# A change to a kernel

A Trainium2 kernel in raw Bass. Each change is traced through the code before it is run; then its result is given, and at the end why.

## The inputs

From the reference program:

~~~python
kernel_name = 'mk_adj_resnorm_d2_adj_64_ac3c1c'
~~~

The reference program's inputs, by name, type and shape:

~~~text
x: float32 [4096, 64]
adj: float32 [4096, 4096]
L0_gnn_W1: float32 [64, 64]
L0_gnn_wih1: float32 [192, 64]
L0_gnn_whh1: float32 [192, 64]
L0_gnn_bih1: float32 [192]
L0_gnn_bhh1: float32 [192]
L0_gnn_W2: float32 [64, 64]
L0_gnn_wih2: float32 [192, 64]
L0_gnn_whh2: float32 [192, 64]
L0_gnn_bih2: float32 [192]
L0_gnn_bhh2: float32 [192]
L1_gnn_weight: float32 [64, 64]
L1_gnn_bias: float32 [64]
~~~

## The kernel

This version passes the check below. Parts that the changes do not touch are left out, as marked.

~~~python
from contextlib import ExitStack
import concourse.bass as bass
from concourse import mybir
F32 = mybir.dt.float32
BF16 = mybir.dt.bfloat16
F16 = mybir.dt.float16
U8 = mybir.dt.uint8
U16 = mybir.dt.uint16
I32 = mybir.dt.int32
U32 = mybir.dt.uint32
ALU = mybir.AluOpType
ACT = mybir.ActivationFunctionType
AX_X = mybir.AxisListType.X
P = 128
N = 4096
D = 64
CW = 512
NCH = N // CW
KT = CW // P
NT = N // P
NP = NT // 2
PW = 2 * CW
SLOTS = 8
NEIGH = 100
GUARD = NT // 2
EDGE_BIT = 7
CODE_ZERO = (1 << EDGE_BIT) + GUARD
CODE_SHIFT = 27
EXP_ONE = 1 << 23
EPS = 1e-5
SET_POOL = 12
BLK = KT * CW
GATES, SIG, TT, TANH, NEWH, RELU, NODE, TO_MID = 1, 2, 3, 4, 5, 6, 7, 8
SUM_A, SUM_B, SUM_C, FOLD, TO_BF, COUNT, START = 7, 11, 15, 1, 3, 5, 6
SQUARE, NORM, SPLIT, CENTER = 8, 9, 14, 15
BLOCKS = {0: 0, 2: 1, 4: 2, 6: 3, 8: 4, 10: 5, 12: 6, 13: 7}
EXPANDS = {1: 2, 3: 3, 5: 4, 7: 5, 9: 6, 11: 7}
CHAIN = {2: 3, 6: 2, 10: 1, 12: 0}
CHAIN_FIRST = {7: (0, 3), 8: (0, 2), 9: (0, 1), 10: (0, 0), 11: (1, 3), 12: (1, 2), 13: (1, 1),
               14: (1, 0)}
LAST_ACT = [(7, 0), (7, 1), (7, 2), (7, 3), (7, 4), (7, 6)]
LAST_DVE = [(6, 7), (6, 0), (6, 1), (6, 2), (6, 3), (6, 5), (6, 4), (6, 6), (7, 5), (7, 7)]
LAST_ACT_STEPS, LAST_DVE_STEPS = [13, 15], [1, 2, 4, 6, 8, 10, 12, 13]
AT_RZ, AT_N, AT_W2, AT_WT = 0, 2 * P, 4 * P, 4 * P + D
AT_BI, AT_BH, AT_BN = AT_WT + D, AT_WT + D + 2, AT_WT + D + 4
CONSTS = AT_BN + 2
BY_ACT = 4
def chain_step(j, k):
    return 4 * j + (3 - k) + 1 + (j > 3)
def build(nc, adj_t, x_t, x_pairs, w1, consts, bias, out, h_dram):
    with ExitStack() as ctx:
        def sb(name, shape, dt):
            return ctx.enter_context(nc.sbuf_tensor(name, shape, dt))
        def sem(name):
            return ctx.enter_context(nc.semaphore(name))
# ... lines 56 to 61 left out
        s_mid = sb("s_mid", [P, NT * D], F32)
# ... lines 63 to 65 left out
        run = [sb(f"run{i}", [P, N], U8) for i in range(2)]
        s_bf = sb("s_bf", [P, CW], BF16)
        mx = sb("mx", [P, CW], F32)
        m_high_t = sb("m_high_t", [P, CW], F32)
        m_high = m_high_t[0:D, :]
        t_n = m_high_t[D:P, :]
        rz = sb("rz", [P, CW], F32)
        n_g = sb("n_t", [P, CW], F32)[D:P, :]
        h_c = sb("h_c", [P, CW], F32)
        sq = sb("sq", [P, KT, D], F32)
        x1s = sb("x1s", [P, KT, 2, D], F32)
        x1, sup_f = x1s[:, :, 0, :], x1s[:, :, 1, :]
# ... lines 78 to 83 left out
        const = sb("const", [P, CONSTS], F32)
        w_rz = [const[:, AT_RZ + i * P:AT_RZ + (i + 1) * P] for i in range(2)]
        w_n = [const[:, AT_N + i * P:AT_N + (i + 1) * P] for i in range(2)]
        w_2 = const[:, AT_W2:AT_W2 + D]
        w_t = const[:, AT_WT:AT_WT + D]
        b_i, b_h, b_n = [const[:, at:at + 2] for at in (AT_BI, AT_BH, AT_BN)]
        w_1 = sb("w_1", [P, P], F32)
        b_rz = sb("b_rz", [P, 2], F32)
        ones_f = sb("ones_f", [D, P], F32)
        w_max = sb("w_max", [P, 4], F32)
        unscale = sb("unscale", [P, 1], F32)
        centre_s = sb("centre_s", [P, D], F32)
        w_s = sb("w_s", [D, D], F32)
        bias_b = sb("bias_b", [P, KT, D], F32)
        ident2 = sb("ident2", [P, D], F32)
        to_x1s = sb("to_x1s", [P, 2 * D], F32)
        centre, to_sup = to_x1s[:, 0:D], to_x1s[:, D:2 * D]
        tri = sb("tri", [P, P], BF16)
        code_bias = sb("code_bias", [P, 1], F32)
        m_acc = [ctx.enter_context(nc.psum_tensor(f"m_acc{i}", [P, CW], F32)) for i in range(2)]
        rz_ps, n_ps = [ctx.enter_context(nc.psum_tensor(name, [P, CW], F32))
                       for name in ("rz_ps", "n_ps")]
        node_ps = rz_ps
        out_ps = [ctx.enter_context(nc.psum_tensor(f"out{i}", [P, CW], F32)) for i in range(4)]
        count_ps, spare_ps = out_ps[0:2], out_ps[3]
        end_ps = out_ps + [m_acc[0], m_acc[1], n_ps, rz_ps]
        def block(j, i):
            at = ((NCH - 1 - j) * NCH + NCH - 1 - i) * BLK
            return codes[:, at:at + BLK]
        def edges(c, b, first, n):
            at = (c * NCH + b) * BLK + first * CW
            return codes[:, at:at + n * CW]
        def quads(b, first, n):
            return codes[:, :].bitcast(U16).rearrange(
                "p (c b e) -> p c b e", c=NCH, b=NCH)[:, first:first + n, b, :]
        def tile_edges(c, k, dt):
            at = c * NCH * BLK
            return codes[:, at:at + NCH * BLK].bitcast(dt).rearrange(
                "p (b k i) -> p b k i", b=NCH, k=KT)[:, :, k, :]
        def running(n, dt):
            return run[n % 2][:, :].bitcast(dt).rearrange("p (b i) -> p b i", b=NCH)
        def acc(i):
            return block(0, i).bitcast(F32)
        def acc_part(i, part):
            return acc(i).rearrange("p (t h d) -> p t h d", h=2, d=D)[:, :, part, :]
# ... lines 129 to 132 left out
        def halves(ps):
            return ps[:, :].rearrange("p (k h d) -> p k h d", h=2, d=D)
# ... lines 135 to 138 left out
        s_bf_made, count_done, start_made = sem("s_bf_made"), sem("count_done"), sem("start_made")
        run_made, codes_made = sem("run_made"), sem("codes_made")
        xw_done, xw_copied = sem("xw_done"), sem("xw_copied")
        high_copied, m_ready = sem("high_copied"), sem("m_ready")
        state_in, rz_done, gates_done = sem("state_in"), sem("rz_done"), sem("gates_done")
        rz_made = sem("rz_made")
        t_made, n_made, d_made, h_made = sem("t_made"), sem("n_made"), sem("d_made"), sem("h_made")
        h_stored, node_done, s_mid_made = sem("h_stored"), sem("node_done"), sem("s_mid_made")
        x_c_in, sq_made, sums_of_sq = sem("x_c_in"), sem("sq_made"), sem("sums_of_sq")
# ... lines 148 to 157 left out
        set_pool, set_dve, scale_made = sem("set_pool"), sem("set_dve"), sem("scale_made")
        w_max_made, bound_done = sem("w_max_made"), sem("bound_done")
        w_s_done, w_s_made, to_sup_done = sem("w_s_done"), sem("w_s_made"), sem("to_sup_done")
        to_sup_made = sem("to_sup_made")
        blk = ctx.enter_context(nc.Block())
        @blk.sync
        def _(sp):
            def load_x(c):
                at = slice(c * 2 * P, (c + 1) * 2 * P)
                sp.dma_start(x_sb[:, at], x_pairs[:, at]).then_inc(x_in[c], 16)
            def state(g, src):
                if g > 0:
                    sp.wait_ge(d_made, 3 * (g - 1) + 1)
                sp.dma_start(mx[D:P, :], src).then_inc(state_in, 16)
            def chunk(g):
                s = g - NCH
                ch = g if s < 0 else NCH - 1 - s
                for q in range(NP):
                    n = g * NP + q
                    if n >= SLOTS:
                        sp.wait_ge(pair_used, n - SLOTS + 1)
                        if n - SLOTS < NCH * NP:
                            sp.wait_ge(mask_made, n - SLOTS + 1)
                    if q == NP - 1:
                        if s < 0:
                            state(g, x_t[:, bass.ts(ch, CW)])
                        else:
                            sp.wait_ge(h_stored, 16 * NCH)
                            state(g, h_dram[:, bass.ts(ch, CW)])
                            if s > 0:
                                sp.wait_ge(node_done, g)
                            sp.dma_start(h_c[0:D, :], x_t[:, bass.ts(ch, CW)]).then_inc(x_c_in, 16)
                    sp.dma_start(stream[:, n % SLOTS, :], adj_t[ch, q])\
                        .then_inc(adj_in[n % SLOTS], 16)
                    if g == 0 and q % 2 == 0 and q < NP - 2:
                        load_x(q // 2 + 1)
                    if g == 0 and q == 4:
                        sp.dma_start(const[:, :], consts).then_inc(consts_loaded, 16)
                        sp.dma_start(bias_b[:, :, :], bias).then_inc(consts_loaded, 16)
            sp.dma_start(w_1[:, :], w1).then_inc(w1_in, 16)
            load_x(0)
            for g in range(2 * NCH):
# ... lines 200 to 209 left out
        def _(pe):
# ... lines 211 to 231 left out
            def count(b):
# ... lines 233 to 235 left out
                nc.tensor.matmul(count_ps[b % 2][:, :], tri[:, :], s_bf[:, :],
                                 start=True, stop=True).then_inc(count_done, 1)
            def gates(g):
                layer = g // NCH
                pe.wait_ge(m_ready, g + 1)
                pe.wait_ge(state_in, 16 * (g + 1))
                if g > 0:
                    pe.wait_ge(h_made, g)
                    if layer == 0 or g == NCH:
                        pe.wait_ge(s_mid_made, g)
                    else:
                        pe.wait_ge(x1_made, g - NCH)
                nc.tensor.matmul(rz_ps[:, :], w_rz[layer], mx[:, :], start=True, stop=True)\
                    .then_inc(rz_done, 1)
                nc.tensor.matmul(n_ps[:, :], w_n[layer], mx[:, :], start=True, stop=True)\
                    .then_inc(gates_done, 1)
            def node(g):
                layer = g // NCH
                pe.wait_ge(h_made, g + 1)
                if layer:
                    pe.wait_ge(x_c_in, 16 * (g - NCH + 1))
                    pe.wait_ge(to_sup_made, 1)
                lo, rhs = (0, to_x1s) if layer else (D, w_2)
                n = 2 * D if layer else D
                for k in range(KT):
                    last = nc.tensor.matmul(node_ps[:, k * n:(k + 1) * n],
                                            h_c[lo:P, k * P:(k + 1) * P], rhs[lo:P, :],
                                            start=True, stop=True)
                last.then_inc(node_done, 1)
            def share(to, w, start, stop):
                for t in range(KT):
                    for k in range(KT):
                        last = nc.tensor.matmul(to[:, t * P:(t + 1) * P],
                                                w[:, k * CW + t * P:k * CW + (t + 1) * P],
                                                sup[:, k, :, :], start=start and t + k == 0,
                                                stop=stop and t + k == 2 * KT - 2)
                return last
# ... lines 273 to 322 left out
            def pass2(s):
                g = NCH + s
                for q in range(NP):
                    if s >= 2 and q in BLOCKS:
                        product_block(s - 2, BLOCKS[q])
                    if q == 0:
                        pe.wait_ge(m_ready, g - 1)
                        if s == 0:
                            pe.wait_ge(s_mid_made, NCH - 1)
                    if s == 0 and q == NP - KT // 2:
                        pe.wait_ge(s_mid_made, NCH)
                    product(g, q, s_mid)
                    if q == GATES:
                        gates(g - 1)
                    if s == 0 and q == COUNT:
                        count(NCH - 1)
                    if q == NODE:
                        node(g - 1)
# ... lines 341 to 356 left out
            pe.wait_ge(sums_of_sq, NCH)
            last_block(j, 6, end_ps[6], True, False).then_inc(held_done, 1)
            pe.wait_ge(sup_made, NCH)
            for i in range(NCH):
                last_block(NCH - 1, i, end_ps[i], i == NCH - 1, True).then_inc(block_done, 1)
        @blk.scalar
        def _(act):
            def high(g):
                act.wait_ge(pair_used, (g + 1) * NP)
                if g > 0:
                    act.wait_ge(m_ready, g)
                nc.scalar.activation(m_high, m_acc[g % 2][D:P, :], ACT.Copy)\
                    .then_inc(high_copied, 1)
            def to_bf(b):
                act.wait_ge(sum_made, 6 * (b + 1))
                if b > 0:
                    act.wait_ge(count_done, b)
                nc.scalar.activation(s_bf[:, :], sums[:, 0:CW // 2].bitcast(U8), ACT.Copy)\
                    .then_inc(s_bf_made, 1)
            def sigmoids(g):
                layer = g // NCH
                act.wait_ge(rz_done, g + 1)
                if g > 0:
                    act.wait_ge(d_made, 3 * g)
                nc.scalar.activation(rz[:, :], rz_ps[:, :], ACT.Sigmoid,
                                     bias=b_rz[:, layer:layer + 1]).then_inc(rz_made, 1)
            def tanh(g):
                layer = g // NCH
                act.wait_ge(t_made, 2 * (g + 1))
                nc.scalar.activation(n_g, t_n, ACT.Tanh,
                                     bias=b_n[D:P, layer:layer + 1]).then_inc(n_made, 1)
            def relu(g):
                act.wait_ge(d_made, 3 * (g + 1))
                if g > 0:
                    act.wait_ge(node_done, g)
                    act.wait_ge(h_stored, 16 * min(g, NCH))
                nc.scalar.activation(h_c[D:P, :], t_n, ACT.Relu).then_inc(h_made, 1)
                if g < NCH:
                    act.wait_ge(h_made, g + 1)
                    act.dma_start(h_dram[:, bass.ts(g, CW)], h_c[D:P, :]).then_inc(h_stored, 16)
            def square(s):
                act.wait_ge(node_done, NCH + s + 1)
                if s > 0:
                    act.wait_ge(sums_of_sq, s)
                nc.scalar.activation(sq[:, :, :], halves(node_ps)[:, :, 0, :], ACT.Square)\
                    .then_inc(sq_made, 1)
            def split_high(s):
                act.wait_ge(x1_made, s + 1)
                if s == NCH - 1:
                    act.wait_ge(held_done, 1)
                elif s > 0:
                    act.wait_ge(block_done, s * NCH)
                nc.scalar.activation(sup[:, :, 0, :], sup_f, ACT.Copy).then_inc(sup_high, 1)
# ... lines 410 to 416 left out
            def expand_last(n):
                j, i = LAST_ACT[n]
                act.wait_ge(codes_made, 4 * (j + 1))
                nc.scalar.activation(last_w(j, i).bitcast(U16), block(j, i), ACT.Relu,
                                     bias=code_bias[:, :], scale=float(P)).then_inc(last_by_act, 1)
# ... lines 422 to 432 left out
                        tanh(b - 1)
                    if q == RELU:
                        relu(b - 1)
            def pass2(s):
                g = NCH + s - 1
                for q in range(NP):
                    if q == 0:
                        high(g)
                    if q == SIG:
                        sigmoids(g)
                    if s == 0 and q == TO_BF:
                        to_bf(NCH - 1)
                    if q == TANH:
                        tanh(g)
                    if q == RELU:
                        relu(g)
                    if s >= 1:
                        if q == SQUARE:
                            square(s - 1)
                        if q == SPLIT:
                            split_high(s - 1)
                    if s >= 2 and q in EXPANDS:
                        expand(s - 2, EXPANDS[q])
                    if 1 <= s < NCH - 1 and q == NP - 1:
                        expand(s - 1, 0)
                        expand(s - 1, 1)
                    if s == NCH - 1 and q in LAST_ACT_STEPS:
                        expand_last(LAST_ACT_STEPS.index(q))
# ... lines 461 to 465 left out
            expand_last(2)
            tanh(g)
            expand_last(3)
            relu(g)
            square(NCH - 1)
            expand_last(4)
            split_high(NCH - 1)
            expand_last(5)
            for i in range(NCH):
                act.wait_ge(y_made, i + 1)
                nc.scalar.activation(ysq[:, i], y[:, i], ACT.Square).then_inc(sq_made, 1)
                b = i - 3
                if 0 <= b < BY_ACT:
                    act.wait_ge(rstd_made, NCH + b + 1)
                    for k in range(KT):
                        last = nc.scalar.activation(o_n[:, b, k, :], y[:, b, k, :],
                                                    ACT.Copy, scale=rstd[:, b, k:k + 1])
                    last.then_inc(o_by_act, 1)
        @blk.gpsimd
        def _(pool):
            nc.gpsimd.memset(ident2[:, :], 0.0).then_inc(set_pool, 1)
            nc.gpsimd.memset(tri[:, :], -1.0).then_inc(set_pool, 1)
            nc.gpsimd.memset(code_bias[:, :], -float(P * CODE_ZERO)).then_inc(set_pool, 1)
            nc.gpsimd.memset(mhalf[:, :], -0.5).then_inc(set_pool, 1)
            nc.gpsimd.memset(centre, -1.0 / D).then_inc(set_pool, 1)
            nc.gpsimd.memset(stat[:, :, :], 0.0).then_inc(set_pool, 1)
            nc.gpsimd.memset(ones_f[:, :], 1.0).then_inc(set_pool, 1)
            pool.wait_ge(set_pool, 7)
            nc.gpsimd.affine_select(out=ident2[:, :], in_=ident2[:, :], compare_op=ALU.not_equal,
                                    fill=1.0, base=0, pattern=[[-1, D]],
                                    channel_multiplier=1).then_inc(set_pool, 2)
            nc.gpsimd.affine_select(out=tri[:, :], in_=tri[:, :], compare_op=ALU.is_gt, fill=0.0,
                                    base=0, pattern=[[-1, P]], channel_multiplier=1)\
                .then_inc(set_pool, 1)
            pool.wait_ge(set_pool, 10)
            nc.gpsimd.affine_select(out=ident2[:, :], in_=ident2[:, :], compare_op=ALU.not_equal,
                                    fill=1.0, base=-D, pattern=[[-1, D]],
                                    channel_multiplier=1).then_inc(set_pool, 2)
            def to_rstd(c, r):
                pool.wait_ge(var_made, c + 1)
                nc.gpsimd.tensor_tensor(rstd[:, r, :], var[:, r, :], mhalf[:, :], ALU.pow)\
                    .then_inc(rstd_made, 1)
            def add_bias(c):
                pool.wait_ge(x1_made, c + 1)
                if c > 0:
                    pool.wait_ge(x1b_made, c)
                nc.gpsimd.tensor_tensor(xb[:, :, :], x1, bias_b[:, :, :], ALU.add)\
                    .then_inc(xb_made, 1)
# ... lines 514 to 525 left out
        def _(dve):
            def xw_copy(c):
                dve.wait_ge(xw_done, c + 1)
                at = s_in[:, c * KT * D:(c + 1) * KT * D]
                nc.vector.tensor_copy(
                    at.rearrange("p (h k d) -> p k h d", h=2, k=2),
                    (rz_ps, n_ps)[c % 2][:, 0:KT * D].rearrange("p (k h d) -> p k h d", h=2, k=2))\
                    .then_inc(xw_copied, 1)
# ... lines 534 to 537 left out
            def constants():
                dve.wait_ge(bound_done, 1)
                nc.vector.tensor_scalar(w_max[:, 1:2], spare_ps[:, 0:1], 2.0 ** -100, None,
                                        ALU.max).then_inc(set_dve, 1)
                dve.wait_ge(set_dve, 1)
                nc.vector.tensor_scalar(w_max[:, 2:3].bitcast(I32), w_max[:, 1:2].bitcast(I32),
                                        0x7F800000, None, ALU.bitwise_and).then_inc(set_dve, 1)
                nc.vector.tensor_tensor(b_rz[:, :], b_i, b_h, ALU.add)\
                    .then_inc(set_dve, 1)
                dve.wait_ge(set_dve, 2)
                nc.vector.tensor_scalar(w_max[:, 3:4].bitcast(I32), w_max[:, 2:3].bitcast(I32),
                                        -1.0, 254.0 * EXP_ONE, ALU.mult, ALU.add)\
                    .then_inc(set_dve, 1)
                dve.wait_ge(set_pool, SET_POOL)
                nc.vector.tensor_tensor(centre, centre, ident2[:, :], ALU.add)\
                    .then_inc(set_dve, 1)
                dve.wait_ge(set_dve, 5)
                nc.vector.tensor_scalar(centre_s[:, :], centre, w_max[:, 3:4], 2.0 ** 7,
                                        ALU.mult, ALU.mult).then_inc(scale_made, 1)
                nc.vector.tensor_scalar(unscale[:, :], w_max[:, 2:3], 2.0 ** (CODE_SHIFT - 7),
                                        None, ALU.mult).then_inc(set_dve, 1)
            def mask(b, q):
                n = b * NP + q
                dve.wait_ge(adj_in[n % SLOTS], 16 * (n // SLOTS + 1))
                nc.vector.tensor_scalar(edges(q // 2, b, 2 * (q % 2), 2), stream[:, n % SLOTS, :],
                                        0.0, None, ALU.not_equal).then_inc(mask_made, 1)
            def sum_quads(b, part):
                to = sums.rearrange("p (c e) -> p c e", c=2)
                dve.wait_ge(mask_made, b * NP + 8 + 4 * part)
                if part == 0:
                    dve.wait_ge(xw_done, 4)
# ... lines 569 to 571 left out
                else:
                    dve.wait_ge(sum_made, 6 * b + part)
                    left, right = to, quads(b, 2 + 2 * part, 2)
                nc.vector.tensor_tensor(to, left, right, ALU.add).then_inc(sum_made, 1)
            def fold_sums(b):
                for step, n in enumerate((2 * CW, CW, CW // 2)):
                    dve.wait_ge(sum_made, 6 * b + 3 + step)
                    nc.vector.tensor_tensor(sums[:, 0:n], sums[:, 0:n], sums[:, n:2 * n], ALU.add)\
                        .then_inc(sum_made, 1)
            def start_run(b):
                dve.wait_ge(count_done, b + 1)
                nc.vector.tensor_scalar(run[0][:, bass.ts(b, CW)], count_ps[b % 2][:, :],
                                        -float(NEIGH), float(NEIGH + GUARD), ALU.max, ALU.add)\
                    .then_inc(start_made, 1)
            def chain(j, k):
                c, n = NCH - 1 - j, chain_step(j, k) - 1
                if n == 0:
                    dve.wait_ge(start_made, NCH)
                else:
                    dve.wait_ge(run_made, n)
                    dve.wait_ge(codes_made, 4 * j + 3 - k)
                if (j, k) != (NCH - 1, 0):
                    nc.vector.tensor_tensor(running(n + 1, U16), running(n, U16),
                                            tile_edges(c, k, U16), ALU.subtract)\
                        .then_inc(run_made, 1)
                    dve.wait_ge(run_made, n + 1)
                at = tile_edges(c, k, U32)
                nc.vector.scalar_tensor_tensor(at, at, EDGE_BIT, running(n, U32),
                                               ALU.logical_shift_left, ALU.bitwise_or)\
                    .then_inc(codes_made, 1)
                if (j, k) == (3, 0):
                    dve.wait_ge(codes_made, 16)
                    nc.vector.tensor_scalar(run[(n + 2) % 2][:, :], run[(n + 1) % 2][:, :],
                                            float(GUARD), None, ALU.max).then_inc(run_made, 1)
            def combine(g):
                dve.wait_ge(pair_used, (g + 1) * NP)
                dve.wait_ge(high_copied, g + 1)
                if g > 0:
                    dve.wait_ge(gates_done, g)
                nc.vector.tensor_tensor(mx[0:D, :], m_acc[g % 2][0:D, :], m_high, ALU.add)\
                    .then_inc(m_ready, 1)
            def n_input(g):
                layer = g // NCH
                dve.wait_ge(rz_made, g + 1)
                dve.wait_ge(gates_done, g + 1)
                if g > 0:
                    dve.wait_ge(h_made, g)
                nc.vector.scalar_tensor_tensor(t_n, n_ps[0:D, :], b_n[0:D, layer:layer + 1],
                                               rz[0:D, :], ALU.add, ALU.mult).then_inc(t_made, 1)
                dve.wait_ge(t_made, 2 * g + 1)
                nc.vector.tensor_tensor(t_n, t_n, n_ps[D:P, :], ALU.add).then_inc(t_made, 1)
            def new_h(g):
                dve.wait_ge(n_made, g + 1)
                nc.vector.tensor_tensor(t_n, mx[D:P, :], n_g, ALU.subtract).then_inc(d_made, 1)
                dve.wait_ge(d_made, 3 * g + 1)
                nc.vector.tensor_tensor(t_n, t_n, rz[D:P, :], ALU.mult).then_inc(d_made, 1)
                dve.wait_ge(d_made, 3 * g + 2)
                nc.vector.tensor_tensor(t_n, t_n, n_g, ALU.add).then_inc(d_made, 1)
            def to_s_mid(c):
                dve.wait_ge(node_done, c + 1)
                nc.vector.tensor_copy(s_mid[:, bass.ts(c, KT * D)], node_ps[:, 0:KT * D])\
                    .then_inc(s_mid_made, 1)
            xw_copy(0)
            for b in range(NCH):
                for q in range(NP):
# ... lines 637 to 647 left out
                    if b > 0:
# ... lines 649 to 651 left out
                            n_input(b - 1)
                        if q == NEWH:
                            new_h(b - 1)
                        if q == START:
                            start_run(b - 1)
                        if q == TO_MID:
                            to_s_mid(b - 1)
                    if b == 1 and q == 9:
                        dve.wait_ge(w_s_done, 1)
                        nc.vector.tensor_copy(w_s[:, :], spare_ps[0:D, 0:D]).then_inc(w_s_made, 1)
                    if b == 1 and q == 13:
                        dve.wait_ge(to_sup_done, 1)
                        nc.vector.tensor_copy(to_sup, spare_ps[:, D:2 * D])\
                            .then_inc(to_sup_made, 1)
            def sum_squares(n, r, src):
                dve.wait_ge(sq_made, n + 1)
                nc.vector.tensor_reduce(stat[:, r, :], src, AX_X, ALU.add).then_inc(sums_of_sq, 1)
            def add_eps(n, r):
                dve.wait_ge(sums_of_sq, n + 1)
                nc.vector.tensor_scalar(var[:, r, :], stat[:, r, :], 1.0 / D, EPS,
                                        ALU.mult, ALU.add).then_inc(var_made, 1)
            def make_x1s():
                nc.vector.tensor_tensor(x1s[:, :, :, :].rearrange("p k h d -> p k (h d)"),
# ... lines 675 to 677 left out
            def variance(s):
                sum_squares(s, 0, sq[:, :, :])
                add_eps(s, 0)
# ... lines 681 to 702 left out
            def expand_last(n):
                j, i = LAST_DVE[n]
                if n == 0:
                    dve.wait_ge(wexp_made, 5 * NCH)
                dve.wait_ge(codes_made, 4 * (j + 1))
                nc.vector.tensor_scalar(last_w(j, i).bitcast(U16), block(j, i), float(P),
                                        -float(P * CODE_ZERO), ALU.mult, ALU.add)\
                    .then_inc(last_by_dve, 1)
# ... lines 711 to 719 left out
            def pass2(s):
                g = NCH + s - 1
                for q in range(NP):
                    if q == 0:
                        combine(g)
                    if s == 0 and q == FOLD:
                        fold_sums(NCH - 1)
                    if q == TT:
                        n_input(g)
                    if q == NEWH:
                        new_h(g)
                    if s == 0 and q == START:
                        start_run(NCH - 1)
                    if s == 0 and q == TO_MID:
                        to_s_mid(NCH - 1)
                    if s >= 1:
                        if q == NORM:
                            variance(s - 1)
                        if q == NORM + 1:
                            norm(s - 1)
                        if q == SPLIT:
                            split_low(s - 1)
                        if q == CENTER:
                            centre_x1b(s - 1)
                    if s == 0 and q in CHAIN_FIRST:
                        chain(*CHAIN_FIRST[q])
                    if 0 < s < NCH - 1 and q in CHAIN:
                        chain(s + 1, CHAIN[q])
                    if s >= 2 and q in BLOCKS:
                        accumulate(s - 2, BLOCKS[q])
                    if s == NCH - 1 and q in LAST_DVE_STEPS:
                        expand_last(LAST_DVE_STEPS.index(q))
            for s in range(NCH):
                pass2(s)
            def x1b_nodes(i):
                return x1b[:, i * KT * D:(i + 1) * KT * D].rearrange("p (k d) -> p k d", d=D)
            def base(i):
                dve.wait_ge(parts_summed, i + 1)
                dve.wait_ge(x1b_made, i + 1)
                nc.vector.scalar_tensor_tensor(x1b_nodes(i), acc_part(i, 0), unscale[:, 0:1],
                                               x1b_nodes(i), ALU.mult, ALU.add)\
                    .then_inc(base_made, 1)
# ... lines 762 to 767 left out
            n_input(g)
            expand_last(8)
            new_h(g)
            expand_last(9)
            base(1)
            base(2)
            base(3)
# ... lines 775 to 780 left out
            centre_x1b(NCH - 1)
            def end_part(i, part):
                return halves(end_ps[i])[:, :, part, :]
            def scale_out(i):
# ... lines 785 to 810 left out
def kernel(x, adj, L0_gnn_W1, L0_gnn_wih1, L0_gnn_whh1, L0_gnn_bih1, L0_gnn_bhh1, L0_gnn_W2,
# ... lines 812 to 819 left out
    consts = np.zeros((P, CONSTS), np.float32)
    for i, (wih, whh, bi, bh) in enumerate((
# ... lines 822 to 825 left out
        consts[D:P, AT_RZ + i * P:AT_RZ + (i + 1) * P] = whh_t[:, 0:P]
        consts[0:D, AT_N + i * P + D:AT_N + (i + 1) * P] = wih_t[:, P:3 * D]
        consts[D:P, AT_N + i * P:AT_N + i * P + D] = whh_t[:, P:3 * D]
        consts[:, AT_BI + i], consts[:, AT_BH + i] = bi[0:P], bh[0:P]
        consts[0:D, AT_BN + i], consts[D:P, AT_BN + i] = bh[P:3 * D], bi[P:3 * D]
    consts[D:P, AT_W2:AT_W2 + D] = L0_gnn_W2
    consts[0:D, AT_WT:AT_WT + D] = np.asarray(L1_gnn_weight).T
    w1 = np.zeros((P, P), np.float32)
    w1[0:D, 0:D] = w1[D:P, D:P] = L0_gnn_W1
# ... lines 835 to 844 left out
    aps = {name: nc.dram_tensor(f"in_{name}", a.shape, mybir.dt.from_np(a.dtype),
                                kind="ExternalInput").ap() for name, a in arrays.items()}
    out = nc.dram_tensor("out_nodes", (N, D), F32, kind="ExternalOutput").ap()
    h_dram = nc.dram_tensor("h_dram", (D, N), F32, kind="Internal").ap()
    aps["bias"] = aps["bias"].unsqueeze(1).to_broadcast([P, KT, D])
    build(nc, out=out.rearrange("(p c k) d -> c p k d", k=KT, p=P), h_dram=h_dram, **aps)
    r = run_bass_kernel_spmd(nc, [{f"in_{name}": a for name, a in arrays.items()}], core_ids=[0])
    return r.results[0]["out_nodes"]
~~~

## The check

Each version is built for the chip and then run in the instruction-level simulator with its race detector on. The run must end, and the outputs must be finite and agree with the reference within bounds. A version can fail by a data race, a semaphore race, a deadlock, NaN or inf, wrong values, a read of memory that it has not written, or a refusal by the build. The simulator fills memory that was never written with NaN and refuses most reads of bytes that still belong to an earlier tile. The race detector takes semaphore waits and drains, with what follows from them, as order. Queue order serves between TensorE's matmuls and transposes, except in the row-tile case below; on another engine it does not order a compute instruction's write after an earlier compute instruction's read, whatever the distance. It also counts as data races, when nothing orders them, two engines on one PSUM bank and 32-partition quadrant, reads included; two matmuls from different row tiles of one tiling mode into one bank and quadrant; and two Pool instructions in which different Q7 cores both read or both write the same 16 partitions, the cores being counted from each operand's start partition. A wait on an engine's compute instruction covers its earlier compute instructions. Most reads of SBUF or PSUM bytes last written under another tensor's name are refused, padding included.

## Change 1, to the kernel above

~~~diff
--- before.py
+++ after.py
@@ -28,7 +28,8 @@
 CODE_SHIFT = 27
 EXP_ONE = 1 << 23
 EPS = 1e-5
-SET_POOL = 12
+SET_POOL = 14
+HW = CW // 2
 BLK = KT * CW
 GATES, SIG, TT, TANH, NEWH, RELU, NODE, TO_MID = 1, 2, 3, 4, 5, 6, 7, 8
 SUM_A, SUM_B, SUM_C, FOLD, TO_BF, COUNT, START = 7, 11, 15, 1, 3, 5, 6
@@ -41,9 +42,9 @@
 LAST_ACT = [(7, 0), (7, 1), (7, 2), (7, 3), (7, 4), (7, 6)]
 LAST_DVE = [(6, 7), (6, 0), (6, 1), (6, 2), (6, 3), (6, 5), (6, 4), (6, 6), (7, 5), (7, 7)]
 LAST_ACT_STEPS, LAST_DVE_STEPS = [13, 15], [1, 2, 4, 6, 8, 10, 12, 13]
-AT_RZ, AT_N, AT_W2, AT_WT = 0, 2 * P, 4 * P, 4 * P + D
-AT_BI, AT_BH, AT_BN = AT_WT + D, AT_WT + D + 2, AT_WT + D + 4
-CONSTS = AT_BN + 2
+AT_RZ, AT_N, AT_W2, AT_WT = 0, 2 * P, 4 * P, 5 * P
+AT_BI, AT_BH, AT_BNI, AT_BNH = AT_WT + D, AT_WT + D + 4, AT_WT + D + 8, AT_WT + D + 10
+CONSTS = AT_BNH + 2
 BY_ACT = 4
 def chain_step(j, k):
     return 4 * j + (3 - k) + 1 + (j > 3)
@@ -66,12 +67,14 @@
         run = [sb(f"run{i}", [P, N], U8) for i in range(2)]
         s_bf = sb("s_bf", [P, CW], BF16)
         mx = sb("mx", [P, CW], F32)
-        m_high_t = sb("m_high_t", [P, CW], F32)
-        m_high = m_high_t[0:D, :]
-        t_n = m_high_t[D:P, :]
+        m_high = sb("m_high", [D, CW], F32)
+        t_n = sb("t_n", [P, HW], F32)
         rz = sb("rz", [P, CW], F32)
-        n_g = sb("n_t", [P, CW], F32)[D:P, :]
-        h_c = sb("h_c", [P, CW], F32)
+        r_g, z_g = rz[:, 0:HW], rz[:, HW:CW]
+        n_g = sb("n_g", [P, HW], F32)
+        xh = sb("xh", [P, HW], F32)
+        x_res = sb("x_res", [P, HW], F32)
+        h_c = sb("h_c", [P, HW], F32)
         sq = sb("sq", [P, KT, D], F32)
         x1s = sb("x1s", [P, KT, 2, D], F32)
         x1, sup_f = x1s[:, :, 0, :], x1s[:, :, 1, :]
@@ -84,11 +87,12 @@
         const = sb("const", [P, CONSTS], F32)
         w_rz = [const[:, AT_RZ + i * P:AT_RZ + (i + 1) * P] for i in range(2)]
         w_n = [const[:, AT_N + i * P:AT_N + (i + 1) * P] for i in range(2)]
-        w_2 = const[:, AT_W2:AT_W2 + D]
+        w_2 = const[:, AT_W2:AT_W2 + P]
         w_t = const[:, AT_WT:AT_WT + D]
-        b_i, b_h, b_n = [const[:, at:at + 2] for at in (AT_BI, AT_BH, AT_BN)]
+        b_i, b_h = const[:, AT_BI:AT_BI + 4], const[:, AT_BH:AT_BH + 4]
+        b_ni, b_nh = const[:, AT_BNI:AT_BNI + 2], const[:, AT_BNH:AT_BNH + 2]
         w_1 = sb("w_1", [P, P], F32)
-        b_rz = sb("b_rz", [P, 2], F32)
+        b_rz = sb("b_rz", [P, 4], F32)
         ones_f = sb("ones_f", [D, P], F32)
         w_max = sb("w_max", [P, 4], F32)
         unscale = sb("unscale", [P, 1], F32)
@@ -96,10 +100,11 @@
         w_s = sb("w_s", [D, D], F32)
         bias_b = sb("bias_b", [P, KT, D], F32)
         ident2 = sb("ident2", [P, D], F32)
-        to_x1s = sb("to_x1s", [P, 2 * D], F32)
-        centre, to_sup = to_x1s[:, 0:D], to_x1s[:, D:2 * D]
+        to_x1s = sb("to_x1s", [P, 2 * P], F32)
+        centre = sb("centre", [P, D], F32)
         tri = sb("tri", [P, P], BF16)
         code_bias = sb("code_bias", [P, 1], F32)
+        start_bias = sb("start_bias", [P, 1], F32)
         m_acc = [ctx.enter_context(nc.psum_tensor(f"m_acc{i}", [P, CW], F32)) for i in range(2)]
         rz_ps, n_ps = [ctx.enter_context(nc.psum_tensor(name, [P, CW], F32))
                        for name in ("rz_ps", "n_ps")]
@@ -141,6 +146,7 @@
         xw_done, xw_copied = sem("xw_done"), sem("xw_copied")
         high_copied, m_ready = sem("high_copied"), sem("m_ready")
         state_in, rz_done, gates_done = sem("state_in"), sem("rz_done"), sem("gates_done")
+        xh_in, guarded = sem("xh_in"), sem("guarded")
         rz_made = sem("rz_made")
         t_made, n_made, d_made, h_made = sem("t_made"), sem("n_made"), sem("d_made"), sem("h_made")
         h_stored, node_done, s_mid_made = sem("h_stored"), sem("node_done"), sem("s_mid_made")
@@ -165,10 +171,11 @@
             def load_x(c):
                 at = slice(c * 2 * P, (c + 1) * 2 * P)
                 sp.dma_start(x_sb[:, at], x_pairs[:, at]).then_inc(x_in[c], 16)
-            def state(g, src):
+            def state(g, src, src_h):
                 if g > 0:
                     sp.wait_ge(d_made, 3 * (g - 1) + 1)
                 sp.dma_start(mx[D:P, :], src).then_inc(state_in, 16)
+                sp.dma_start(xh[:, :], src_h).then_inc(xh_in, 16)
             def chunk(g):
                 s = g - NCH
                 ch = g if s < 0 else NCH - 1 - s
@@ -180,13 +187,14 @@
                             sp.wait_ge(mask_made, n - SLOTS + 1)
                     if q == NP - 1:
                         if s < 0:
-                            state(g, x_t[:, bass.ts(ch, CW)])
+                            state(g, x_t[:, bass.ts(ch, CW)], x_pairs[:, bass.ts(ch, HW)])
                         else:
                             sp.wait_ge(h_stored, 16 * NCH)
-                            state(g, h_dram[:, bass.ts(ch, CW)])
+                            state(g, h_dram[ch].rearrange("(e d) w -> d e w", e=2), h_dram[ch])
                             if s > 0:
-                                sp.wait_ge(node_done, g)
-                            sp.dma_start(h_c[0:D, :], x_t[:, bass.ts(ch, CW)]).then_inc(x_c_in, 16)
+                                sp.wait_ge(h_made, g)
+                            sp.dma_start(x_res[:, :], x_pairs[:, bass.ts(ch, HW)])\
+                                .then_inc(x_c_in, 16)
                     sp.dma_start(stream[:, n % SLOTS, :], adj_t[ch, q])\
                         .then_inc(adj_in[n % SLOTS], 16)
                     if g == 0 and q % 2 == 0 and q < NP - 2:
@@ -245,21 +253,24 @@
                         pe.wait_ge(s_mid_made, g)
                     else:
                         pe.wait_ge(x1_made, g - NCH)
-                nc.tensor.matmul(rz_ps[:, :], w_rz[layer], mx[:, :], start=True, stop=True)\
-                    .then_inc(rz_done, 1)
-                nc.tensor.matmul(n_ps[:, :], w_n[layer], mx[:, :], start=True, stop=True)\
-                    .then_inc(gates_done, 1)
+                for to, w, done in ((rz_ps, w_rz[layer], rz_done), (n_ps, w_n[layer], gates_done)):
+                    for part in range(2):
+                        for e in range(2):
+                            last = nc.tensor.matmul(to[e * D:(e + 1) * D, bass.ts(part, HW)],
+                                                    w[:, part * D:(part + 1) * D],
+                                                    mx[:, e * HW:(e + 1) * HW],
+                                                    start=True, stop=True)
+                        if part:
+                            last.then_inc(done, 1)
             def node(g):
                 layer = g // NCH
                 pe.wait_ge(h_made, g + 1)
                 if layer:
-                    pe.wait_ge(x_c_in, 16 * (g - NCH + 1))
-                    pe.wait_ge(to_sup_made, 1)
-                lo, rhs = (0, to_x1s) if layer else (D, w_2)
-                n = 2 * D if layer else D
-                for k in range(KT):
-                    last = nc.tensor.matmul(node_ps[:, k * n:(k + 1) * n],
-                                            h_c[lo:P, k * P:(k + 1) * P], rhs[lo:P, :],
+                    pe.wait_ge(to_sup_made, 4)
+                rhs, n = (to_x1s, 2 * D) if layer else (w_2, D)
+                to = node_ps[:, 0:KT * n].rearrange("p (e k n) -> p k e n", e=2, n=n)
+                for k in range(2):
+                    last = nc.tensor.matmul(to[:, k], h_c[:, k * P:(k + 1) * P], rhs[:, :],
                                             start=True, stop=True)
                 last.then_inc(node_done, 1)
             def share(to, w, start, stop):
@@ -365,7 +376,7 @@
                 act.wait_ge(pair_used, (g + 1) * NP)
                 if g > 0:
                     act.wait_ge(m_ready, g)
-                nc.scalar.activation(m_high, m_acc[g % 2][D:P, :], ACT.Copy)\
+                nc.scalar.activation(m_high[:, :], m_acc[g % 2][D:P, :], ACT.Copy)\
                     .then_inc(high_copied, 1)
             def to_bf(b):
                 act.wait_ge(sum_made, 6 * (b + 1))
@@ -375,25 +386,35 @@
                     .then_inc(s_bf_made, 1)
             def sigmoids(g):
                 layer = g // NCH
-                act.wait_ge(rz_done, g + 1)
-                if g > 0:
-                    act.wait_ge(d_made, 3 * g)
-                nc.scalar.activation(rz[:, :], rz_ps[:, :], ACT.Sigmoid,
-                                     bias=b_rz[:, layer:layer + 1]).then_inc(rz_made, 1)
+                for part in range(2):
+                    act.wait_ge(rz_done, g + 1)
+                    if g > 0:
+                        act.wait_ge(t_made, 2 * g - 1) if part == 0 else act.wait_ge(d_made, 3 * g)
+                    nc.scalar.activation(rz[:, bass.ts(part, HW)], rz_ps[:, bass.ts(part, HW)],
+                                         ACT.Sigmoid,
+                                         bias=b_rz[:, 2 * layer + part:2 * layer + part + 1])\
+                        .then_inc(rz_made, 1)
             def tanh(g):
                 layer = g // NCH
                 act.wait_ge(t_made, 2 * (g + 1))
-                nc.scalar.activation(n_g, t_n, ACT.Tanh,
-                                     bias=b_n[D:P, layer:layer + 1]).then_inc(n_made, 1)
+                nc.scalar.activation(n_g[:, :], t_n[:, :], ACT.Tanh,
+                                     bias=b_ni[:, layer:layer + 1]).then_inc(n_made, 1)
             def relu(g):
                 act.wait_ge(d_made, 3 * (g + 1))
                 if g > 0:
                     act.wait_ge(node_done, g)
-                    act.wait_ge(h_stored, 16 * min(g, NCH))
-                nc.scalar.activation(h_c[D:P, :], t_n, ACT.Relu).then_inc(h_made, 1)
-                if g < NCH:
-                    act.wait_ge(h_made, g + 1)
-                    act.dma_start(h_dram[:, bass.ts(g, CW)], h_c[D:P, :]).then_inc(h_stored, 16)
+                    act.wait_ge(h_stored, 16 * g)
+                nc.scalar.activation(h_c[:, :], t_n[:, :], ACT.Relu).then_inc(h_made, 1)
+                act.wait_ge(h_made, g + 1)
+                act.dma_start(h_dram[g], h_c[:, :]).then_inc(h_stored, 16)
+            def to_s_mid(c):
+                act.wait_ge(node_done, c + 1)
+                nc.scalar.activation(s_mid[:, bass.ts(c, KT * D)], node_ps[:, 0:KT * D], ACT.Copy)\
+                    .then_inc(s_mid_made, 1)
+            def start_run(b):
+                act.wait_ge(count_done, b + 1)
+                nc.scalar.activation(run[0][:, bass.ts(b, CW)], count_ps[b % 2][:, :], ACT.Relu,
+                                     bias=start_bias[:, :]).then_inc(start_made, 1)
             def square(s):
                 act.wait_ge(node_done, NCH + s + 1)
                 if s > 0:
@@ -433,6 +454,10 @@
                         tanh(b - 1)
                     if q == RELU:
                         relu(b - 1)
+                    if q == START:
+                        start_run(b - 1)
+                    if q == TO_MID:
+                        to_s_mid(b - 1)
             def pass2(s):
                 g = NCH + s - 1
                 for q in range(NP):
@@ -444,8 +469,13 @@
                         to_bf(NCH - 1)
                     if q == TANH:
                         tanh(g)
-                    if q == RELU:
-                        relu(g)
+                    if s == 0:
+                        if q == RELU:
+                            relu(g)
+                        if q == START:
+                            start_run(NCH - 1)
+                        if q == TO_MID:
+                            to_s_mid(NCH - 1)
                     if s >= 1:
                         if q == SQUARE:
                             square(s - 1)
@@ -466,7 +496,6 @@
             expand_last(2)
             tanh(g)
             expand_last(3)
-            relu(g)
             square(NCH - 1)
             expand_last(4)
             split_high(NCH - 1)
@@ -487,17 +516,19 @@
             nc.gpsimd.memset(tri[:, :], -1.0).then_inc(set_pool, 1)
             nc.gpsimd.memset(code_bias[:, :], -float(P * CODE_ZERO)).then_inc(set_pool, 1)
             nc.gpsimd.memset(mhalf[:, :], -0.5).then_inc(set_pool, 1)
-            nc.gpsimd.memset(centre, -1.0 / D).then_inc(set_pool, 1)
+            nc.gpsimd.memset(centre[:, :], -1.0 / D).then_inc(set_pool, 1)
             nc.gpsimd.memset(stat[:, :, :], 0.0).then_inc(set_pool, 1)
             nc.gpsimd.memset(ones_f[:, :], 1.0).then_inc(set_pool, 1)
-            pool.wait_ge(set_pool, 7)
+            nc.gpsimd.memset(start_bias[:, :], float(NEIGH)).then_inc(set_pool, 1)
+            nc.gpsimd.memset(to_x1s[:, :], 0.0).then_inc(set_pool, 1)
+            pool.wait_ge(set_pool, 9)
             nc.gpsimd.affine_select(out=ident2[:, :], in_=ident2[:, :], compare_op=ALU.not_equal,
                                     fill=1.0, base=0, pattern=[[-1, D]],
                                     channel_multiplier=1).then_inc(set_pool, 2)
             nc.gpsimd.affine_select(out=tri[:, :], in_=tri[:, :], compare_op=ALU.is_gt, fill=0.0,
                                     base=0, pattern=[[-1, P]], channel_multiplier=1)\
                 .then_inc(set_pool, 1)
-            pool.wait_ge(set_pool, 10)
+            pool.wait_ge(set_pool, 12)
             nc.gpsimd.affine_select(out=ident2[:, :], in_=ident2[:, :], compare_op=ALU.not_equal,
                                     fill=1.0, base=-D, pattern=[[-1, D]],
                                     channel_multiplier=1).then_inc(set_pool, 2)
@@ -549,10 +580,10 @@
                                         -1.0, 254.0 * EXP_ONE, ALU.mult, ALU.add)\
                     .then_inc(set_dve, 1)
                 dve.wait_ge(set_pool, SET_POOL)
-                nc.vector.tensor_tensor(centre, centre, ident2[:, :], ALU.add)\
+                nc.vector.tensor_tensor(centre[:, :], centre[:, :], ident2[:, :], ALU.add)\
                     .then_inc(set_dve, 1)
                 dve.wait_ge(set_dve, 5)
-                nc.vector.tensor_scalar(centre_s[:, :], centre, w_max[:, 3:4], 2.0 ** 7,
+                nc.vector.tensor_scalar(centre_s[:, :], centre[:, :], w_max[:, 3:4], 2.0 ** 7,
                                         ALU.mult, ALU.mult).then_inc(scale_made, 1)
                 nc.vector.tensor_scalar(unscale[:, :], w_max[:, 2:3], 2.0 ** (CODE_SHIFT - 7),
                                         None, ALU.mult).then_inc(set_dve, 1)
@@ -578,15 +609,14 @@
                     dve.wait_ge(sum_made, 6 * b + 3 + step)
                     nc.vector.tensor_tensor(sums[:, 0:n], sums[:, 0:n], sums[:, n:2 * n], ALU.add)\
                         .then_inc(sum_made, 1)
-            def start_run(b):
-                dve.wait_ge(count_done, b + 1)
-                nc.vector.tensor_scalar(run[0][:, bass.ts(b, CW)], count_ps[b % 2][:, :],
-                                        -float(NEIGH), float(NEIGH + GUARD), ALU.max, ALU.add)\
-                    .then_inc(start_made, 1)
+            def guard():
+                dve.wait_ge(start_made, NCH)
+                nc.vector.tensor_scalar(run[0][:, :].bitcast(U16), run[0][:, :].bitcast(U16),
+                                        float(GUARD * 257), None, ALU.add).then_inc(guarded, 1)
             def chain(j, k):
                 c, n = NCH - 1 - j, chain_step(j, k) - 1
                 if n == 0:
-                    dve.wait_ge(start_made, NCH)
+                    dve.wait_ge(guarded, 1)
                 else:
                     dve.wait_ge(run_made, n)
                     dve.wait_ge(codes_made, 4 * j + 3 - k)
@@ -608,29 +638,37 @@
                 dve.wait_ge(high_copied, g + 1)
                 if g > 0:
                     dve.wait_ge(gates_done, g)
-                nc.vector.tensor_tensor(mx[0:D, :], m_acc[g % 2][0:D, :], m_high, ALU.add)\
+                nc.vector.tensor_tensor(mx[0:D, :], m_acc[g % 2][0:D, :], m_high[:, :], ALU.add)\
                     .then_inc(m_ready, 1)
             def n_input(g):
                 layer = g // NCH
-                dve.wait_ge(rz_made, g + 1)
+                dve.wait_ge(rz_made, 2 * g + 1)
                 dve.wait_ge(gates_done, g + 1)
                 if g > 0:
                     dve.wait_ge(h_made, g)
-                nc.vector.scalar_tensor_tensor(t_n, n_ps[0:D, :], b_n[0:D, layer:layer + 1],
-                                               rz[0:D, :], ALU.add, ALU.mult).then_inc(t_made, 1)
+                nc.vector.scalar_tensor_tensor(t_n[:, :], n_ps[:, 0:HW], b_nh[:, layer:layer + 1],
+                                               r_g, ALU.add, ALU.mult).then_inc(t_made, 1)
                 dve.wait_ge(t_made, 2 * g + 1)
-                nc.vector.tensor_tensor(t_n, t_n, n_ps[D:P, :], ALU.add).then_inc(t_made, 1)
+                nc.vector.tensor_tensor(t_n[:, :], t_n[:, :], n_ps[:, HW:CW], ALU.add)\
+                    .then_inc(t_made, 1)
             def new_h(g):
                 dve.wait_ge(n_made, g + 1)
-                nc.vector.tensor_tensor(t_n, mx[D:P, :], n_g, ALU.subtract).then_inc(d_made, 1)
+                dve.wait_ge(xh_in, 16 * (g + 1))
+                nc.vector.tensor_tensor(t_n[:, :], xh[:, :], n_g[:, :], ALU.subtract)\
+                    .then_inc(d_made, 1)
                 dve.wait_ge(d_made, 3 * g + 1)
-                nc.vector.tensor_tensor(t_n, t_n, rz[D:P, :], ALU.mult).then_inc(d_made, 1)
+                dve.wait_ge(rz_made, 2 * g + 2)
+                nc.vector.tensor_tensor(t_n[:, :], t_n[:, :], z_g, ALU.mult).then_inc(d_made, 1)
                 dve.wait_ge(d_made, 3 * g + 2)
-                nc.vector.tensor_tensor(t_n, t_n, n_g, ALU.add).then_inc(d_made, 1)
-            def to_s_mid(c):
-                dve.wait_ge(node_done, c + 1)
-                nc.vector.tensor_copy(s_mid[:, bass.ts(c, KT * D)], node_ps[:, 0:KT * D])\
-                    .then_inc(s_mid_made, 1)
+                nc.vector.tensor_tensor(t_n[:, :], t_n[:, :], n_g[:, :], ALU.add)\
+                    .then_inc(d_made, 1)
+            def residual(g):
+                dve.wait_ge(d_made, 3 * (g + 1))
+                dve.wait_ge(x_c_in, 16 * (g - NCH + 1))
+                dve.wait_ge(node_done, g)
+                dve.wait_ge(h_stored, 16 * NCH)
+                nc.vector.scalar_tensor_tensor(h_c[:, :], t_n[:, :], 0.0, x_res[:, :],
+                                               ALU.max, ALU.add).then_inc(h_made, 1)
             xw_copy(0)
             for b in range(NCH):
                 for q in range(NP):
@@ -652,17 +690,17 @@
                             n_input(b - 1)
                         if q == NEWH:
                             new_h(b - 1)
-                        if q == START:
-                            start_run(b - 1)
-                        if q == TO_MID:
-                            to_s_mid(b - 1)
                     if b == 1 and q == 9:
                         dve.wait_ge(w_s_done, 1)
                         nc.vector.tensor_copy(w_s[:, :], spare_ps[0:D, 0:D]).then_inc(w_s_made, 1)
                     if b == 1 and q == 13:
                         dve.wait_ge(to_sup_done, 1)
-                        nc.vector.tensor_copy(to_sup, spare_ps[:, D:2 * D])\
-                            .then_inc(to_sup_made, 1)
+                        for e in range(2):
+                            rows = slice(e * D, (e + 1) * D)
+                            nc.vector.tensor_copy(to_x1s[rows, e * P:e * P + D], centre[rows, :])\
+                                .then_inc(to_sup_made, 1)
+                            nc.vector.tensor_copy(to_x1s[rows, e * P + D:(e + 1) * P],
+                                                  spare_ps[rows, D:2 * D]).then_inc(to_sup_made, 1)
             def sum_squares(n, r, src):
                 dve.wait_ge(sq_made, n + 1)
                 nc.vector.tensor_reduce(stat[:, r, :], src, AX_X, ALU.add).then_inc(sums_of_sq, 1)
@@ -728,10 +766,10 @@
                         n_input(g)
                     if q == NEWH:
                         new_h(g)
+                        if s >= 1:
+                            residual(g)
                     if s == 0 and q == START:
-                        start_run(NCH - 1)
-                    if s == 0 and q == TO_MID:
-                        to_s_mid(NCH - 1)
+                        guard()
                     if s >= 1:
                         if q == NORM:
                             variance(s - 1)
@@ -768,6 +806,7 @@
             n_input(g)
             expand_last(8)
             new_h(g)
+            residual(g)
             expand_last(9)
             base(1)
             base(2)
@@ -826,9 +865,14 @@
         consts[D:P, AT_RZ + i * P:AT_RZ + (i + 1) * P] = whh_t[:, 0:P]
         consts[0:D, AT_N + i * P + D:AT_N + (i + 1) * P] = wih_t[:, P:3 * D]
         consts[D:P, AT_N + i * P:AT_N + i * P + D] = whh_t[:, P:3 * D]
-        consts[:, AT_BI + i], consts[:, AT_BH + i] = bi[0:P], bh[0:P]
-        consts[0:D, AT_BN + i], consts[D:P, AT_BN + i] = bh[P:3 * D], bi[P:3 * D]
-    consts[D:P, AT_W2:AT_W2 + D] = L0_gnn_W2
+        for e in range(2):
+            rows = slice(e * D, (e + 1) * D)
+            for part in range(2):
+                consts[rows, AT_BI + 2 * i + part] = bi[part * D:(part + 1) * D]
+                consts[rows, AT_BH + 2 * i + part] = bh[part * D:(part + 1) * D]
+            consts[rows, AT_BNI + i], consts[rows, AT_BNH + i] = bi[P:3 * D], bh[P:3 * D]
+    for e in range(2):
+        consts[e * D:(e + 1) * D, AT_W2 + e * D:AT_W2 + (e + 1) * D] = L0_gnn_W2
     consts[0:D, AT_WT:AT_WT + D] = np.asarray(L1_gnn_weight).T
     w1 = np.zeros((P, P), np.float32)
     w1[0:D, 0:D] = w1[D:P, D:P] = L0_gnn_W1
@@ -845,7 +889,7 @@
     aps = {name: nc.dram_tensor(f"in_{name}", a.shape, mybir.dt.from_np(a.dtype),
                                 kind="ExternalInput").ap() for name, a in arrays.items()}
     out = nc.dram_tensor("out_nodes", (N, D), F32, kind="ExternalOutput").ap()
-    h_dram = nc.dram_tensor("h_dram", (D, N), F32, kind="Internal").ap()
+    h_dram = nc.dram_tensor("h_dram", (NCH, P, HW), F32, kind="Internal").ap()
     aps["bias"] = aps["bias"].unsqueeze(1).to_broadcast([P, KT, D])
     build(nc, out=out.rearrange("(p c k) d -> c p k d", k=KT, p=P), h_dram=h_dram, **aps)
     r = run_bass_kernel_spmd(nc, [{f"in_{name}": a for name, a in arrays.items()}], core_ids=[0])
~~~

### Trace

1. Hunks in order:
- Constants: `SET_POOL` becomes 14, `HW` = 256, and new `const` offsets.
- SBUF: `m_high` [64,512]; `t_n`, `n_g`, `xh`, `x_res`, `h_c` [128,256]; `centre`, `start_bias`; `to_x1s` [128,256]; `b_rz` [128,4].
- New semaphores: `xh_in`, `guarded`.
- SP: `state` also loads `xh`; the layer 1 residual goes to `x_res`.
- PE: `gates` issues four matmuls per bank; `node` issues two with block-diagonal weights.
- ACT: `sigmoids` in two parts; `relu` for layer 0 only; gains `to_s_mid` and `start_run`.
- Pool: two more memsets.
- DVE: `guard`, `residual`, new operand shapes, four copies into `to_x1s`.
- Host: bias rows, block-diagonal `L0_gnn_W2`; `h_dram` becomes [8,128,256].

2. Layout. Row `e*64+d`, column w stands for node e*256+w of the chunk. `load_x(c)` already takes 256 columns of `x_pairs` per chunk, and `xw_copy` unfolds h before k, so its tile is h*2+k. That agrees with the new layout.

3. `gates`. For e=1, part=1 the output is `to[64:128, 256:512]` with weights `w[:, 64:128]` and moving `mx[:, 256:512]`: K=128, M=64, N=256. Could the repeated `start=True` spoil data? The Trainium skill (PSUM) says that it clears bits over bank and quadrants, not data. Nothing accumulates here, so the earlier half survives. Both e tiles use all rows and different column quadrants, so no pair comes from different row tiles. `if part:` stands after the e loop, so `rz_done` and `gates_done` rise once per g.

4. Gate meaning. `w_rz` part 0 was rows 0:64 of the old output, which was r; part 1 is z. `w_n` part 0 carries `whh`, part 1 `wih`. `n_input` computes (hidden + `b_nh`) * r, then adds the input half. The host puts bh in `AT_BNH` and bi in `AT_BNI`, in both halves. For layer i, `b_rz` columns 2i and 2i+1 match `2 * layer + part`. Each DVE operation has at most one PSUM tensor.

5. `rz` reuse. For g=1 part 0 waits `t_made` 1, the last r read of g=0; part 1 waits `d_made` 3, after the z read. Readers wait `rz_made` 2g+1 and 2g+2. At g=15 these are 31 and 32 of 32 increments, all on ACT. The counts close.

6. `xh`. State 1 waits `d_made` 1, the operation that reads `xh`. That operation waited for `xh_in` 16, so no second load overlaps the first. The same `d_made` follows `gates_done`, so replacing `mx[D:P]` remains safe although `new_h` no longer reads it.

7. `node`. Layer 0: n=64, view [p,k,e,64] of 256 columns. Layer 1: n=128 over 512 columns. For e=1, k=0 the layer 1 destination starts at column 256, tile 2, matching node 256. Moving widths are 128 and 256, equal to the output counts. Block-diagonal `to_x1s` places centre at e*128 and the support weight at e*128+64, as `halves(node_ps)` expects. The output has more dimensions than the moving operand; `share` already pairs differing ranks the other way.

8. `to_x1s`. The Pool memset precedes the DVE copies through `dve.wait_ge(set_pool, SET_POOL)`. Nine memsets give 9, the next two affine selects 12, the last 14. The waits 9, 12 and 14 match. Four copies give `to_sup_made` 4, which `node(8)` awaits. `centre` is its own tensor, filled by Pool and then DVE before `set_dve` 5.

9. Layer 0 `h_c`. `relu(1)` waits `node_done` 1 and `h_stored` 16, so neither the old PE read nor the store is live. The eighth store gives 128. Chunk 8 waits 128 before reading `h_dram`.

10. Layer 1. `residual(8)` waits `d_made` 27, `x_c_in` 16, `node_done` 8 and `h_stored` 128. Does mixing ACT and DVE increments of `h_made` race? ACT's eighth comes before the last store, and `residual(8)` waits for that store, so DVE's ninth is ordered after it. The value is max(t,0)+x. The old product gave both inputs the same centre and support matrices, so the sum is equivalent.

11. `x_res` and SP progress. Chunk 9 waits `h_made` 9 before overwriting x for chunk 8. `residual(8)` runs at DVE step 5 of pass2(1); its state and residual loads were queued in chunk 8. `gates(8)` is at PE step 1 and needs only earlier products; SP blocks only on pair 15 of chunk 9. No cycle. At the end `residual(15)` needs `x_c_in` 128 and `node_done` 15, both available before `node(15)`.

12. Removed layer 1 relu. `n_input(g)` still waits `h_made` g, now raised by the reader `residual(g-1)`. ACT overwrites `n_g` after `t_made` 2(g+1), issued after the last `new_h(g-1)` read. Nothing loses its order.

13. `start_run`. Relu(count+100) equals max(count,-100)+100. `guard` adds 4112 to each U16, 16 per byte. The counts come from -1 weights, so a byte ends at most 116, without carry; the fp32 ALU is exact there. `guard` waits `start_made` 8, and `chain` waits `guarded` 1. ACT issues run 7 at step 6, after PE count at step 5. The wait bringing `tri` to PE, and thereby likely ordering `start_bias`, is in the elided part of `count` or before it.

14. `to_s_mid` on ACT waits `node_done`; PE waits `s_mid_made` before reusing `rz_ps` or reading `s_mid`. At pass2(0), node is step 7, copy step 8, PE wait step 14. This is ordered and live.

15. Builder limits. The layer 1 state DMA reads [64,2,256] into `mx[D:P, :]` [64,512]. The counts agree at 32768 and every run is contiguous, with partitions in dim 0; the Trainium skill does not say whether the builder demands equal ranks. SBUF growth is about 2 KiB per partition; the full total cannot be formed from the printed lines.

16. Weighing. No printed line shows a fault. The riskiest new access is DVE writing `h_c` in `residual`, closed by `dve.wait_ge(node_done, g)` and `dve.wait_ge(h_stored, 16 * NCH)`. The residual doubt is a builder refusal over the DMA rank or space. The forecast is a pass.

Verdict before the run: it passes the check (chance of passing: 77 in 100).

### Result

The version passed the check. It also gave the right result on a Trainium2 chip.

## Why change 1 passed

A near version failed with a data race:

~~~text
PsumBankConflict: PSUM bank conflict (core 0): Activation READ(rz_ps) and the earlier PE WRITE(rz_ps) both use PSUM bank 2, partitions 0-31, and nothing orders them: the earlier instruction is PE instruction #56 and engine Activation is only synchronized with PE instructions through #55.
Prior Instruction I-885 :  PE Matmult out=[dt.float32@rz_ps_set+256:[[512, 64], [1, 256]]] in=[dt.float32@mx_set:[[512, 128], [1, 256]], dt.float32@const_set+64:[[716, 128], [1, 64]]] start_tensor_calc=True stop_tensor_calc=True tile_size=(128, 64) tile_position=(0, 0) 
[cut]
~~~

From that version to this one:

~~~diff
--- before.py
+++ after.py
@@ -261,5 +261,5 @@
                                                     mx[:, e * HW:(e + 1) * HW],
                                                     start=True, stop=True)
-                        if part or done is rz_done:
+                        if part:
                             last.then_inc(done, 1)
             def node(g):
@@ -388,5 +388,5 @@
                 layer = g // NCH
                 for part in range(2):
-                    act.wait_ge(rz_done, 2 * g + part + 1)
+                    act.wait_ge(rz_done, g + 1)
                     if g > 0:
                         act.wait_ge(t_made, 2 * g - 1) if part == 0 else act.wait_ge(d_made, 3 * g)
~~~

The easiest place to break is the split sigmoid. `rz_ps` is one PSUM bank: `gates` fills columns 0 to 255 with part 0 and columns 256 to 511 with part 1, while ACT reads the halves separately. Disjoint columns give no protection. The check counts two engines on one bank and 32-partition quadrant as a race, and the Trainium skill (PSUM) says that the chip collides there too.

This version increments under `if part:`, on the last of the four `rz_ps` matmuls. Both sigmoid parts wait `act.wait_ge(rz_done, g + 1)`, so even the part 0 read follows every write to the bank. A wait on that matmul covers the earlier ones.

The near version also incremented after part 0 (`if part or done is rz_done:`), and part 0 of the sigmoid waited only `2 * g + part + 1`. Its message names the PE write at `rz_ps_set+256`, 64 partitions from tile position (0, 0): part 1, e = 0. ACT was synchronized only through #55, which by issue order is part 0, e = 1. The two differing hunks close exactly this gap. For the next g, `h_made` and `d_made` order the sigmoid reads before PE writes again.

The trace in hindsight. The forecast was right. Step 3 records the deciding fact, that `rz_done` rises once per g, but never ties it to ACT reading half of a bank that PE still fills. Step 5 treats only reuse of the SBUF tensor `rz`, and step 16 ranks `h_c` in `residual` as riskiest.

Step 11 is false in "SP blocks only on pair 15 of chunk 9": SP also waits `pair_used` before every pair there. The new `h_made` wait does stand at pair 15, so the absence of a cycle holds.

The recounted 14, 27, 128, 116 and about 2 KiB agree. The pass settles the DMA rank and space doubts of step 15. Step 13 rested on left-out lines for `start_bias`.

To carry over. When one gate read is split into column halves of a single PSUM bank, check that even the first half's wait covers the last TensorE write to that bank and quadrant that is not itself ordered after that read, not only the writes to its own columns.
